# A change to a kernel

A Trainium2 kernel in raw Bass for eight cores. Each change is traced through the code before it is run; then its result is given, and at the end why.

## The inputs

From the reference program:

~~~python
kernel_name = 'mk_sandwich_d1_jaxref_1024_01be95'
def setup_inputs(seed: int = 0):
    np.random.seed(seed)
    _w = jnp.asarray
    def _L0_attn_setup():
        import jax, jax.numpy as jnp
        import numpy as np
        key = jax.random.key(seed)
        k1, k2, k3 = jax.random.split(key, 3)
        N, S, D = (8, 2048, 1024)
        x = jax.random.normal(k1, (N, S, D), dtype=jnp.float32)
        std = np.sqrt(2.0 / D).astype(np.float32)
        w_lhs = jax.random.normal(k2, (1, 1, D), dtype=jnp.float32) * std
        w_rhs = jax.random.normal(k3, (1, 1, D), dtype=jnp.float32) * std
        return {'x': x, 'w_lhs': w_lhs, 'w_rhs': w_rhs}
    _L0_attn_in = _L0_attn_setup()
    def _L0_ffn_setup():
        import jax, jax.numpy as jnp
        import numpy as np
        N_EXPERTS = 8
        TOP_K = 2
        D_MODEL = 1024
        HIDDEN = 4096
        ROUTED_H = 1024
        BATCH, SEQ = (2, 4096)
        key = jax.random.key(seed)
        ks = jax.random.split(key, 8)
        std = 0.02
        return {'x': jax.random.normal(ks[0], (BATCH, SEQ, D_MODEL), dtype=jnp.float32), 'w12': std * jax.random.normal(ks[1], (N_EXPERTS, 2 * ROUTED_H, D_MODEL), dtype=jnp.float32), 'w3': std * jax.random.normal(ks[2], (N_EXPERTS, D_MODEL, ROUTED_H), dtype=jnp.float32), 'shared_w1': std * jax.random.normal(ks[3], (HIDDEN, D_MODEL), dtype=jnp.float32), 'shared_w2': std * jax.random.normal(ks[4], (HIDDEN, D_MODEL), dtype=jnp.float32), 'shared_w3': std * jax.random.normal(ks[5], (D_MODEL, HIDDEN), dtype=jnp.float32), 'router_w': std * jax.random.normal(ks[6], (N_EXPERTS, D_MODEL), dtype=jnp.float32), 'expert_bias': jnp.zeros((N_EXPERTS,), dtype=jnp.float32)}
    _L0_ffn_in = _L0_ffn_setup()
    _d = {
        "L0_attn_x": _L0_attn_in["x"],
        "L0_attn_w_lhs": _L0_attn_in["w_lhs"],
        "L0_attn_w_rhs": _L0_attn_in["w_rhs"],
        "L0_ffn_w12": _L0_ffn_in["w12"],
        "L0_ffn_w3": _L0_ffn_in["w3"],
        "L0_ffn_shared_w1": _L0_ffn_in["shared_w1"],
        "L0_ffn_shared_w2": _L0_ffn_in["shared_w2"],
        "L0_ffn_shared_w3": _L0_ffn_in["shared_w3"],
        "L0_ffn_router_w": _L0_ffn_in["router_w"],
        "L0_ffn_expert_bias": _L0_ffn_in["expert_bias"],
    }
    _x0 = _d["L0_attn_x"]
    _d["L0_attn_x"] = jax.random.normal(jax.random.fold_in(jax.random.key(seed), 1), (8, 2048, 1024), dtype=_x0.dtype)
    del _x0
    return _d
~~~

## The kernel

This version passes the check below. Parts that the changes do not touch are left out, as marked.

~~~python
import numpy as np
import concourse.bass as bass
import concourse.mybir as mybir
from concourse.bass_utils import run_bass_kernel_spmd
F32 = mybir.dt.float32
BF16 = mybir.dt.bfloat16
I32 = mybir.dt.int32
U32 = mybir.dt.uint32
AX = mybir.AxisListType.X
ALU = mybir.AluOpType
ACT = mybir.ActivationFunctionType
P = 128
D = 1024
NCD = D // P
H_SH = 4096
NEXP = 8
RH = 1024
EPS = 1e-5
# ... lines 19 to 28 stand in the diff
        if name == set_name:
            return idx
    raise KeyError(set_name)
def build_program():
    QB = 512
    NQB = T // QB
    QT_PER_B = QB // P
    nc = bass.Bass("TRN2", target_bir_lowering=False)
    x_d = nc.dram_tensor("x", [T, D], F32, kind="ExternalInput").ap()
    wl_d = nc.dram_tensor("wl", [P, NCD], F32, kind="ExternalInput").ap()
    wr_d = nc.dram_tensor("wr", [P, NCD], F32, kind="ExternalInput").ap()
    ws_d = [nc.dram_tensor(f"ws{u}", [P, n * 3 * KB], F32, kind="ExternalInput").ap()
# ... lines 41 to 51 stand in the diff
    SB_BASE = nc.lookup_mloc(_arena).addr
    def sb_at(name, shape, dtype, off):
        fb = int(np.prod(shape[1:])) * mybir.dt.size(dtype)
        assert 0 <= off and off + fb <= ARENA_B, (name, off)
        return nc.alloc_sbuf_tensor_at(name, shape, dtype, offset=SB_BASE + off)
    a_fm = sb_at("afm", [P, NCD, T], BF16, 0)
    n1_fm = sb_at("n1fm", [P, NCD, T], BF16, 32 * KB)
    n1_tm = [sb_at(f"n1tm{i}", [P, D], BF16, (68 + 2 * i) * KB) for i in range(NT)]
    P_T = [sb_at(f"pt{b}", [P, NT, QB], BF16, (100 + 16 * b) * KB) for b in range(NQB)]
    x_off = [164, 168, 172, 192, 148, 152, 156, 160]
    x_r = [sb_at(f"xr{b}", [P, D], F32, o * KB) for b, o in enumerate(x_off)]
    sq = [sb_at(f"sq{b}", [P, NCD, P], BF16, (176 + 2 * b) * KB) for b in range(2)]
    zrow = sb_at("zrow", [P, D], BF16, 180 * KB)
    lnb = [sb_at(f"lnb{b}", [1, 512], F32, o * KB) for b, o in enumerate((182, 188))]
    negb_row = sb_at("negb", [1, T], BF16, 184 * KB)
# ... lines 67 to 73 stand in the diff
    s_w12 = [[s_all[b][n - 2][:, 0:2 * n, :].rearrange("p (n k) (c q) -> p n k c q", k=2, q=P)
              for n in (2, 3)] for b in range(2)]
    s_w3 = [[s_all[b][n - 2][:, 2 * n:3 * n, :] for n in (2, 3)] for b in range(2)]
    e_all = [sb_at(f"eall_{h}", [P, 12, KB], BF16, e_off[h]) for h in range(2)]
    e_w12 = [e_all[h][:, 0:8, :].rearrange("p (k c2) (c1 q) -> p k (c2 c1) q", k=2, q=512) for h in range(2)]
    e_w3 = [e_all[h][:, 8:12, :] for h in range(2)]
    acc = [sb_at(f"acc{i}", [P, D], F32, (116 + 4 * i) * KB) for i in range(NT)]
    xT = sb_at("xT", [P, NCD, P], BF16, 180 * KB)
    xst = sb_at("xst", [P, D], BF16, 182 * KB)
    G = sb_at("G", [P, D], BF16, 184 * KB)
    GT = sb_at("GT", [P, NCD, P], BF16, 186 * KB)
# ... lines 85 to 100 stand in the diff
    osb = [sb_at(f"osb{b}", [P, D], F32, (108 + 4 * b) * KB) for b in range(2)]
    pp = 196 * KB
    def sb_seq(name, shape, dtype):
        nonlocal pp
        t = sb_at(name, shape, dtype, pp)
        fb = int(np.prod(shape[1:])) * mybir.dt.size(dtype)
        pp += (fb + 63) // 64 * 64
        return t
    wlv = sb_seq("wlv", [P, NCD], F32)
# ... lines 110 to 115 stand in the diff
    pp = 202 * KB
    mhalf = sb_seq("mhalf", [P, 1], F32)
    onesb = sb_seq("onesb", [P, P], BF16)
# ... lines 119 to 142 stand in the diff
            self.gs = []
        def alloc(self, name, shape, dtype=F32):
            g = nc.psum_tensor(name, shape, dtype)
            h = g.__enter__()
            self.gs.append(g)
# ... lines 148 to 159 left out
    avp = [phC.alloc(f"avp{b}", [P, D], F32) for b in range(2)]
    denp = [phC.alloc(f"denp{b}", [P, 1], F32) for b in range(2)]
    logit = phC.alloc("logit", [P, 512], F32)
    tp2 = phC.alloc("tp2", [P, NCD, P], BF16)
# ... lines 164 to 166 left out
    ob = [phD.alloc(f"ob{i}", [P, 512], F32) for i in range(4)]
# ... lines 168 to 173 left out
    phE.close()
    sem_guards = []
    def mksem(name):
        g = nc.semaphore(name)
# ... lines 178 to 190 stand in the diff
    def inc(s, n=1):
        cnt[_sem_name[id(s)]] += n
        return cnt[_sem_name[id(s)]]
    def cur(s):
        return cnt[_sem_name[id(s)]]
    ops = {"sync": [], "gpsimd": [], "tensor": [], "scalar": [], "vector": []}
    def E(eng, fn, drain=False):
        ops[eng].append((fn, drain))
    def W(eng, s, v):
        E(eng, lambda e, s=s, v=v: e.wait_ge(s, v))
    def dma(eng, out_ap, in_ap, s):
        v = inc(s, 16)
        E(eng, lambda e, o=out_ap, i=in_ap, ss=s: e.dma_start(out=o, in_=i).then_inc(ss, 16))
# ... lines 204 to 210 stand in the diff
    TBL_LNEXP = _act_table_idx(nc, "natural_log_exp_and_others")
    TBL_SIG = _act_table_idx(nc, "sigmoid_and_others")
    TBL_SILU = _act_table_idx(nc, "silu_and_others")
    def load_table(idx):
        E("scalar", lambda e, idx=idx: e.add_instruction(
            mybir.InstLoadActFuncSet(name=nc.get_next_instruction_name(),
                                     act_func_set_id=idx, ins=[], outs=[])))
    load_table(TBL_LNEXP)
    waited = {}
    def wt(eng, tok):
        if tok is None:
            return
        if tok[0] == "dec":
            E(eng, lambda e: e.wait_ge(S[tok[1]], tok[2]).then_inc(S[tok[1]], -tok[2]))
        elif tok[0] == "peek":
            W(eng, S[tok[1]], tok[2])
        elif waited.get((eng, tok[0]), 0) < tok[1]:
            waited[(eng, tok[0])] = tok[1]
            W(eng, S[tok[0]], tok[1])
    def put(eng, fn, sem, drain=False):
        v = inc(S[sem])
        E(eng, lambda e: fn(e).then_inc(S[sem], 1), drain)
        return (sem, v)
    def give(eng, fn, sem):
        E(eng, lambda e: fn(e).then_inc(S[sem], 1))
    def credit(eng, sem, n=1):
        E(eng, lambda e: e.sem_inc(S[sem], n))
    def mm(out, lhsT, rhs, start, stop):
        return lambda e: e.matmul(out, lhsT, rhs, start=start, stop=stop, skip_group_check=True)
    def load(eng, out, in_, sem):
        return (sem, dma(eng, out, in_, S[sem]))
    def load_s_unit(u):
        n = S_UNITS[u]
        sl = u % 2
        dma("gpsimd", s_all[sl][n - 2][:, 0:2 * n, :],
            ws_d[u][:, 0:n * 2 * KB].rearrange("p (a b) -> p a b", b=KB), S[f"ws{sl}"])
        dma("gpsimd", s_all[sl][n - 2][:, 2 * n:3 * n, :],
            ws_d[u][:, n * 2 * KB:n * 3 * KB].rearrange("p (a b) -> p a b", b=KB), S[f"ws{sl}"])
        s_loaded[u] = (f"ws{sl}", cur(S[f"ws{sl}"]))
    def load_e_half(k, h):
        for q in range(3):
            dma("gpsimd", e_all[h][:, 4 * q:4 * q + 4, :],
                we_d[2 * k + h, :, 4 * q * KB:(4 * q + 4) * KB].rearrange("p (a b) -> p a b", b=KB),
                S[f"we{h}"])
        e_loaded[(k, h)] = (f"we{h}", cur(S[f"we{h}"]))
    s_loaded, e_loaded = {}, {}
    def V(fn, drain=True):
        E("vector", fn, drain)
    NXB = len(x_r)
    x_free, x_tok = {}, {}
    def x_load(n, buf):
        wt("sync", x_free.get(buf))
        x_tok[n] = load("sync", x_r[buf][:], x_tiled[n % NT], f"xl{buf}")
    load_table(TBL_LNEXP)
    for i in range(2):
        x_load(i, i)
    for t_, o_ in ((wlv, wl_d[:, :]), (wrv, wr_d[:, :])):
# ... lines 268 to 274 stand in the diff
        cg_tok = load("gpsimd", t_, o_, "s_cg")
    E("vector", lambda e: e.memset(mhalf[:], -0.5))
    E("vector", lambda e: e.memset(tinyv[:], 1e-30))
    E("vector", lambda e: e.memset(zrow[:], 0.0))
    z_tok = put("vector", lambda e: e.memset(zf[:], 0.0), "dve")
    wt("gpsimd", z_tok)
    wt("scalar", z_tok)
    wt("tensor", cg_tok)
    def moments(src, i, mv_):
        b = i % 2
        V(lambda e: e.bn_stats(bns[b][:, 0:6], src[:, 0:512]), False)
        V(lambda e: e.bn_stats(bns[b][:, 6:12], src[:, 512:1024]))
        V(lambda e: e.bn_aggr(mv_[:, 2 * i:2 * i + 2], bns[b][:]))
# ... lines 288 to 296 left out
    def tile(i):
        return slice(i * P, (i + 1) * P)
# ... lines 299 to 338 left out
    def ln1_bound(i):
# ... lines 340 to 352 left out
        row = lnb[blk % 2]
        brow_free[blk] = put("scalar", lambda e: e.activation(
            row[:], brow[blk % 2][:], ACT.Ln, bias=tinyv[0:1, :]), "act", drain=True)
# ... lines 356 to 379 left out
    for s in range(NT + 3):
# ... lines 381 to 394 left out
            if i % QT_PER_B == QT_PER_B - 1:
                ready += [(i // QT_PER_B, it) for it in range(i + 1)]
        for _ in range(2):
# ... lines 398 to 416 stand in the diff
        wt("tensor", exp_tok[b if g == 0 else NQB - 1])
        wt("tensor", y_free.get(g - 2))
        wt("tensor", brow_free[NQB - 1])
        for it in range(NT):
            p = P_T[b][:, it, s * P:(s + 1) * P]
            for h in range(2):
                E("tensor", mm(avp[o][:, h * 512:(h + 1) * 512], p, n1_tm[it][:, h * 512:(h + 1) * 512],
                               it == 0, it == NT - 1))
            f = mm(denp[o][:], p, onesb[:, 0:1], it == 0, it == NT - 1)
            if it == NT - 1:
                av_tok[g] = put("tensor", f, "pe")
            else:
                E("tensor", f)
    def y1(g):
        o = g % 2
        s = slice(g, g + 1)
        wt("vector", av_tok[g])
        V(lambda e: e.tensor_copy(den[:, s], denp[o][:]), False)
        moments(avp[o], g, mvy)
        V(lambda e: e.scalar_tensor_tensor(d2y[:, s], den[:, s], float(EPS), den[:, s], ALU.mult, ALU.mult))
        t = put("vector", lambda e: e.tensor_add(vey[:, s], d2y[:, s], mvy[:, 2 * g + 1:2 * g + 2]), "dve")
        ry_tok[g] = rsqrt(g, ry, vey, t)
    def y2(g):
# ... lines 440 to 442 left out
        wt("vector", x2_tok.get(g - 2))
        wt("vector", n2a_tok.get(g - 2))
        wt("vector", ry_tok[g])
        y_free[g] = x_free[g % 4] = put("vector", lambda e: e.scalar_tensor_tensor(
            x2t[o][:], avp[o][:], ry[:, s], x_r[g % 4][:], ALU.mult, ALU.add), "dve")
        V(lambda e: e.tensor_scalar(
            shift[:, s], mvy[:, 2 * g:2 * g + 1], ry[:, s], -1.0, ALU.mult, ALU.mult))
        moments(x2t[o], g, mv2)
        t = put("vector", lambda e: e.tensor_scalar(
            ve2[:, s], mv2[:, 2 * g + 1:2 * g + 2], float(EPS), None, ALU.add), "dve")
        r2_tok[g] = rsqrt(g, r2, ve2, t)
        wt("sync", y_free[g])
        x2_tok[g] = load("sync", x2s_tiled[g], x2t[o][:], f"x2{o}")
        if g + 4 < NT:
            x_load(NT + g + 4, g % 4)
    def n2a(g):
        o = g % 2
        s = slice(g, g + 1)
        wt("vector", r2_tok[g])
# ... lines 462 to 478 stand in the diff
                E("tensor", f)
        wt("vector", tp2_tok[g])
# ... lines 481 to 499 stand in the diff
        if g >= 1:
            n2a(g - 1)
        if g >= 3:
            logits(g - 3)
# ... lines 504 to 509 stand in the diff
            n2a(NT - 1)
            logits(NT - 3)
        n2t(g)
        if g == NT - 1:
            logits(NT - 2)
            logits(NT - 1)
    wt("gpsimd", av_tok[NT - 1])
    load_e_half(0, 0)
    BT, BX = 2, 3
    pair_free = [y_free[NT - 2], y_free[NT - 1]]
    bank_free = [None] * 4
# ... lines 521 to 525 left out
    state = {}
    s_done, e_done = {}, {}
    rel = []
    hooks = []
    post = {"u": None}
    def p1(u, tb, j, mid=None):
# ... lines 532 to 564 left out
        last_p1[0] = toks[1]
# ... lines 566 to 569 left out
    last_p1 = [None]
# ... lines 571 to 602 left out
    def load_regs(eng, lo_ap, hi_ap):
        wt(eng, state["tab"])
        lo, hi = regs[eng]
        E(eng, lambda e: e.reg_load(lo, lo_ap))
        E(eng, lambda e: e.reg_load(hi, hi_ap))
    def loop(eng, body):
# ... lines 609 to 613 left out
        lo, hi = regs[eng]
        def f(e):
            with e.If_lt(lo, hi):
                with e.Fori(lo, hi) as i:
                    i.min_val, i.max_val = 0, 38
                    reg["i"] = i
                    for fn, dr in inner:
                        fn(e)
                        if dr:
                            e.drain()
# ... lines 624 to 680 left out
    def expert(k, pending):
# ... lines 682 to 728 left out
        bank_free[0], bank_free[1] = ("dec", "cr_of", 1), None
        bank_free[BT], bank_free[BX] = None, ("peek", "cr_xT", 1)
# ... lines 731 to 734 left out
        dve_T()
    def expert_end(k):
        e_S2()
# ... lines 738 to 873 stand in the diff
        if i == 0:
            wt("gpsimd", e_done[(NEXP - 1, "act")])
            wt("gpsimd", ("peek", "cr_ys", 16))
            wt("gpsimd", e_done[NEXP - 1])
        wt("gpsimd", yg_free.get(b))
        for k in range(2):
# ... lines 880 to 886 stand in the diff
        if i % 2 == 0:
            wt("vector", yg_tok[i])
            V(lambda e: e.drain(), False)
            for k in range(2):
                yg_free[b] = put("vector", lambda e, k=k: e.scalar_tensor_tensor(
                    acc[i][:], yg[b][k][:], gt[k][:, i:i + 1], acc[i][:], ALU.mult, ALU.add), "dve", drain=True)
            return
        wt("scalar", yg_tok[i])
        for k in range(2):
            t = put("scalar", lambda e, k=k: e.activation(
                yg[b][k][:], yg[b][k][:], ACT.Copy, scale=gt[k][:, i:i + 1]), "act")
        wt("gpsimd", t)
        t = put("gpsimd", lambda e: e.tensor_tensor(yg[b][0][:], yg[b][0][:], yg[b][1][:], ALU.add), "pool")
        late.append((i, b, t))
    late = []
    def combine_late():
        if late:
            i, b, t = late.pop(0)
            wt("vector", t)
            V(lambda e: e.drain(), False)
            yg_free[b] = put("vector", lambda e: e.tensor_add(acc[i][:], acc[i][:], yg[b][0][:]), "dve", drain=True)
# ... lines 908 to 910 left out
        def f():
            combine_late()
            if i < NT:
                combine(i)
                if i % 2 == 0 and i + 3 < NT:
                    gather(i + 3)
        return f
    def final_stats(i):
        b = i % 2
        a = acc[i]
        V(lambda e: e.drain(), False)
# ... lines 922 to 927 left out
        state[("rstd", i)] = put("gpsimd", lambda e: e.tensor_tensor(
            rstd[:, i:i + 1], vpe[:, i:i + 1], mhalf[:], ALU.pow), "pool")
# ... lines 930 to 938 left out
    def final_out(i):
        b = i % 2
        wt("vector", state[("rstd", i)])
        V(lambda e: e.tensor_scalar(nmr[:, i:i + 1], mv[:, 2 * i:2 * i + 1], -1.0, None, ALU.mult))
        t = put("vector", lambda e: e.scalar_tensor_tensor(
            nmr[:, i:i + 1], nmr[:, i:i + 1], rstd[:, i:i + 1], shift[:, i:i + 1], ALU.mult, ALU.add), "dve")
        wt("scalar", t)
        wt("scalar", state.get(("out", i - 2)))
        t = put("scalar", lambda e: e.activation(osb[b][:], acc[i][:], ACT.Identity,
                                                 bias=nmr[:, i:i + 1], scale=rstd[:, i:i + 1]), "act")
        wt("gpsimd", t)
        wt("gpsimd", state[("x2", i)])
        state[("add", i)] = put("gpsimd", lambda e: e.tensor_tensor(
            osb[b][:], osb[b][:], x2r[i % NX2][:], ALU.add), "pool")
        wt("sync", state[("add", i)])
        state[("out", i)] = load("sync", out_tiled[i, :, :], osb[b][:], f"os{b}")
        if i + NX2 < NT:
            x2_load(i + NX2)
    pending = None
    for u in range(NSU):
# ... lines 959 to 966 stand in the diff
                tok = p1(u, tb, j, None if k is None else expert_mid)
                if before_e0:
                    dve_X()
                if k is not None:
                    expert_end(k)
                    if k + 1 < NEXP:
                        state["next_e"] = k + 1
                elif state.get("next_e") is not None:
                    k = state.pop("next_e")
                    wt("gpsimd", e_done[k - 1])
                    load_e_half(k, 0)
                    load_e_half(k, 1)
# ... lines 979 to 985 stand in the diff
                        x2_load(i)
                    hooks += [combine_hook(i) for i in range(NT + 1)]
            def pend(u=u, tb=tb, b=b, tok=tok):
                t = p2(u, tb, b, tok)
                if tb == 3:
                    s_done[u] = t
                    if u + 2 < NSU:
                        wt("gpsimd", t)
                        load_s_unit(u + 2)
            pending = pend
# ... lines 996 to 1003 stand in the diff
        wt("sync", state[("out", i)])
    with nc.Block() as block:
        def emit(eng, name):
            for f, dr in ops[name]:
                f(eng)
                if dr:
                    eng.drain()
        @block.sync
        def _(eng):
            emit(eng, "sync")
        @block.gpsimd
        def _(eng):
            emit(eng, "gpsimd")
        @block.tensor
        def _(eng):
            emit(eng, "tensor")
        @block.scalar
        def _(eng):
            emit(eng, "scalar")
        @block.vector
# ... lines 1024 to 1031 left out
    return np.ascontiguousarray(np.concatenate([a, b], axis=1))
def _prep_inputs(L0_attn_x, L0_attn_w_lhs, L0_attn_w_rhs, L0_ffn_w12, L0_ffn_w3,
                 L0_ffn_shared_w1, L0_ffn_shared_w2, L0_ffn_shared_w3,
                 L0_ffn_router_w, L0_ffn_expert_bias):
    f = lambda a: np.asarray(a, dtype=np.float32)
# ... lines 1037 to 1041 left out
    for u, n in enumerate(S_UNITS):
        s = slice(h, h + n * P)
        shared[f"ws{u}"] = _tiles(np.stack([w1[s], w2[s]]), w3s[:, s], n)
        h += n * P
    we = np.empty((2 * NEXP, P, 12 * KB), np.float32)
    for e in range(NEXP):
        for hf in range(2):
            s = slice(hf * 512, (hf + 1) * 512)
            a = np.stack([w12[e, :RH][s], w12[e, RH:][s]]).reshape(2, 512, NCD, P).transpose(3, 0, 2, 1)
            b = w3[e][:, s].T.reshape(4, P, D).transpose(1, 0, 2)
            we[2 * e + hf, :, :8 * KB] = a.reshape(P, 8 * KB)
            we[2 * e + hf, :, 8 * KB:] = b.reshape(P, 4 * KB)
# ... lines 1054 to 1065 stand in the diff
                        "rwt": rwt, "cst": cst, **shared})
    return in_maps
def kernel(L0_attn_x, L0_attn_w_lhs, L0_attn_w_rhs, L0_ffn_w12, L0_ffn_w3,
           L0_ffn_shared_w1, L0_ffn_shared_w2, L0_ffn_shared_w3,
           L0_ffn_router_w, L0_ffn_expert_bias):
    in_maps = _prep_inputs(L0_attn_x, L0_attn_w_lhs, L0_attn_w_rhs, L0_ffn_w12,
                           L0_ffn_w3, L0_ffn_shared_w1, L0_ffn_shared_w2,
                           L0_ffn_shared_w3, L0_ffn_router_w, L0_ffn_expert_bias)
    nc = build_program()
    res = run_bass_kernel_spmd(nc, in_maps, core_ids=list(range(len(in_maps))))
    return np.stack([np.asarray(r["out"], dtype=np.float32) for r in res.results])
~~~

## The check

Each version is built for the chip and then run in the instruction-level simulator with its race detector on. The run must end, and the outputs must be finite and agree with the reference within bounds. A version can fail by a data race, a semaphore race, a deadlock, NaN or inf, wrong values, a read of memory that it has not written, or a refusal by the build. The simulator fills memory that was never written with NaN and refuses most reads of bytes that still belong to an earlier tile. The race detector takes semaphore waits and drains, with what follows from them, as order. Queue order serves between TensorE's matmuls and transposes, except in the row-tile case below; on another engine it does not order a compute instruction's write after an earlier compute instruction's read, whatever the distance. It also counts as data races, when nothing orders them, two engines on one PSUM bank and 32-partition quadrant, reads included; two matmuls from different row tiles of one tiling mode into one bank and quadrant; and two Pool instructions in which different Q7 cores both read or both write the same 16 partitions, the cores being counted from each operand's start partition. A wait on an engine's compute instruction covers its earlier compute instructions. Most reads of SBUF or PSUM bytes last written under another tensor's name are refused, padding included.

## Change 1, to the kernel above

~~~diff
--- before.py
+++ after.py
@@ -19,10 +19,14 @@
 KB = 1024
 NT = 16
 T = NT * P
-S_UNITS = [2, 3, 3, 3, 3, 3, 3, 3, 3, 3, 3]
+S_UNITS = [3, 3, 3, 3, 3, 3, 3, 3, 3, 2, 3]
 NSU = len(S_UNITS)
 assert sum(S_UNITS) * P == H_SH
-XS_BLOCKS = 42
+NB = 16
+XS_BLOCKS = NEXP * NB + 2
+YS_BLOCKS = 40
+NR = 4
+NCST = 2 * NR * NEXP + NB + NEXP
 def _act_table_idx(nc, set_name):
     from concourse.hw_specs import get_activation_tables
     for idx, name in enumerate(get_activation_tables(nc.m.arch).keys()):
@@ -41,11 +45,10 @@
             for u, n in enumerate(S_UNITS)]
     we_d = nc.dram_tensor("we", [2 * NEXP, P, 12 * KB], F32, kind="ExternalInput").ap()
     rwt_d = nc.dram_tensor("rwt", [P, NCD * NEXP], F32, kind="ExternalInput").ap()
-    cst_d = nc.dram_tensor("cst", [P, 6 * P], F32, kind="ExternalInput").ap()
+    cst_d = nc.dram_tensor("cst", [P, 3 * P + NCST], F32, kind="ExternalInput").ap()
     x2s_d = nc.dram_tensor("x2s", [T, D], F32, kind="Internal").ap()
-    n2d_d = nc.dram_tensor("n2d", [T, D], BF16, kind="Internal").ap()
     xs_d = nc.dram_tensor("xs", [XS_BLOCKS * P, D], BF16, kind="Internal").ap()
-    ys_d = nc.dram_tensor("ys", [XS_BLOCKS * P, D], F32, kind="Internal").ap()
+    ys_d = nc.dram_tensor("ys", [YS_BLOCKS * P, D], F32, kind="Internal").ap()
     out_d = nc.dram_tensor("out", [T, D], F32, kind="ExternalOutput").ap()
     ARENA_B = 207 * KB
     _arena = nc.alloc_sbuf_tensor("arena0", [P, ARENA_B], mybir.dt.uint8)
@@ -67,7 +70,8 @@
     n2_t = sb_at("n2fm", [P, NCD, T], BF16, 0)
     n2_fm = [n2_t[:, c, :] for c in range(NCD)]
     x2t = [sb_at(f"x2t{b}", [P, D], F32, (176 + 4 * b) * KB) for b in range(2)]
-    n2tm = [sb_at(f"n2tm{b}", [P, D], BF16, (184 + 2 * b) * KB) for b in range(2)]
+    n2_off = [64, 66, 184, 186] + [100 + 2 * b for b in range(8)]
+    n2tm = [sb_at(f"n2tm{b}", [P, D], BF16, o * KB) for b, o in enumerate(n2_off)]
     s_off = [32 * KB, 50 * KB]
     e_off = [68 * KB, 92 * KB]
     s_all = [[sb_at(f"sall_{b}_{n}", [P, n * 3, KB], BF16, s_off[b]) for n in (2, 3)] for b in range(2)]
@@ -85,16 +89,7 @@
     sg = [sb_at(f"sg{b}", [P, 512], F32, (188 + 2 * b) * KB) for b in range(2)]
     ysb = sb_at("ysb", [P, D], F32, 192 * KB)
     SG = [[sb_at(f"SG{b}_{j}", [P, 512], BF16, (196 + 3 * b + j) * KB) for j in range(3)] for b in range(2)]
-    NSTG = 5
-    stg = [sb_at(f"stg{i}", [P, D], BF16, o * KB) for i, o in enumerate((180, 184, 186, 192, 194))]
-    rr = iter(range(16))
-    def rt(name, dtype=F32, n=P):
-        return sb_at(name, [P, n], dtype, 108 * KB + next(rr) * 512)
-    sc, vsc, mx8, ix8, ixf, E1, E2, tmp, prod, M = (
-        rt("sc"), rt("vsc"), rt("mx8"), rt("ix8", U32), rt("ixf"), rt("E1"), rt("E2"),
-        rt("tmp"), rt("prod"), rt("M", BF16))
-    cnt8, nb8, inc8, st8, one8, s12 = (rt("cnt8", n=8), rt("nb8", n=8), rt("inc8", n=8), rt("st8", n=8),
-                                       rt("one8", n=8), rt("s12", n=NT))
+    rprod, rhot = (sb_at(n, [P, P], F32, (192 * KB + i * 512)) for i, n in enumerate(("rprod", "rhot")))
     yg = [[sb_at(f"yg{b}_{k}", [P, D], F32, (68 + 8 * b + 4 * k) * KB) for k in range(2)] for b in range(3)]
     NX2 = 4
     x2r = [sb_at(f"x2r{b}", [P, D], F32, (92 + 4 * b) * KB) for b in range(NX2)]
@@ -110,6 +105,7 @@
     wrv = sb_seq("wrv", [P, NCD], F32)
     wprod = sb_seq("wprod", [P, NCD], F32)
     tinyv = sb_seq("tinyv", [P, 1], F32)
+    zf = sb_seq("zf", [P, P], F32)
     mv1 = sb_seq("mv1", [P, 2 * NT], F32)
     ve1, r1, nm1 = (sb_seq(n, [P, NT], F32) for n in ("ve1", "r1", "nm1"))
     assert pp <= 202 * KB
@@ -119,24 +115,30 @@
     idnb = sb_seq("idnb", [P, P], BF16)
     ltri = sb_seq("ltri", [P, P], BF16)
     rwt_sb = sb_seq("rwt", [P, NCD, NEXP], BF16)
-    biasr = sb_seq("biasr", [P, P], F32)
-    iotaE = sb_seq("iotaE", [P, P], F32)
-    thr = sb_seq("thr", [P, P], F32)
+    RC = NR * NEXP
+    csts = sb_seq("csts", [P, NCST], F32)
+    biasr, iotaE, thr, base0 = (csts[:, 0:RC], csts[:, RC:2 * RC], csts[:, 2 * RC:2 * RC + NB],
+                                csts[:, 2 * RC + NB:NCST])
+    sc, vsc, mx8, ixf, E1, E2, tmp, prod = (
+        sb_seq(n, [P, RC], F32) for n in ("sc", "vsc", "mx8", "ixf", "E1", "E2", "tmp", "prod"))
+    ix8 = sb_seq("ix8", [P, RC], U32)
+    M = sb_seq("M", [P, RC], BF16)
+    base, cnt8, nb8, inc8, st8, one8, delta = (
+        sb_seq(n, [P, NEXP], F32) for n in ("base", "cnt8", "nb8", "inc8", "st8", "one8", "delta"))
+    slot = [sb_seq(f"slot{k}", [P, NT], F32) for k in range(2)]
+    eF = [sb_seq(f"eF{k}", [P, NT], F32) for k in range(2)]
+    idy = [sb_seq(f"idy{k}", [P, NT], U32) for k in range(2)]
     idx = [sb_seq(f"idx{k}", [P, NT], U32) for k in range(2)]
     gt = [sb_seq(f"gate{k}", [P, NT], F32) for k in range(2)]
-    zf = sb_seq("zf", [P, P], F32)
     gs_i = sb_seq("gs_i", [P, NEXP], I32)
     ge_i = sb_seq("ge_i", [P, NEXP], I32)
-    bnst = [sb_seq(f"bnst{b}", [P, 12], F32) for b in range(2)]
+    gap_i = sb_seq("gap_i", [P, NEXP], I32)
     shift = sb_seq("shift", [P, NT], F32)
     mvy, mv2 = (sb_seq(n, [P, 2 * NT], F32) for n in ("mvy", "mv2"))
     vey, ry, d2y, ve2, r2, nm2, den = (
         sb_seq(n, [P, NT], F32) for n in ("vey", "ry", "d2y", "ve2", "r2", "nm2", "den"))
     bns = [sb_seq(f"bns{b}", [P, 12], F32) for b in range(2)]
-    mv = sb_seq("mv", [P, 2 * NT], F32)
-    vpe = sb_seq("vpe", [P, NT], F32)
-    rstd = sb_seq("rstd", [P, NT], F32)
-    nmr = sb_seq("nmr", [P, NT], F32)
+    mv, vpe, rstd, nmr, bnst = mv2, ve2, r2, nm2, bns
     assert pp <= 207 * KB - 64, f"persist overflow {pp}"
     class Ps:
         def __init__(self):
@@ -178,13 +180,13 @@
         h = g.__enter__()
         sem_guards.append(g)
         return h
-    names = ("s_c s_w s_cg s_z x20 x21 n20 n21 "
+    names = ("s_c s_w s_cg s_z x20 x21 "
              "pe act dve pool ws0 ws1 we0 we1 "
              "yg0 yg1 yg2 xr0 xr1 xr2 xr3 os0 os1 "
              "cr_ha cr_hb cr_h1a cr_h2a cr_h1b cr_h2b cr_sa cr_sb cr_tp cr_gt cr_o cr_of "
              "cr_xp cr_xT cr_xl cr_xf cr_y cr_ys").split()
     names += [f"xl{i}" for i in range(8)]
-    names += [f"sg{i}" for i in range(NSTG)] + [f"sct{i}" for i in range(NSTG)]
+    names += [f"sct{i}" for i in range(len(n2tm))]
     S = {n: mksem(n) for n in names}
     cnt = {n: 0 for n in names}
     _sem_name = {id(S[n]): n for n in names}
@@ -204,7 +206,6 @@
         return v
     x_tiled = x_d.rearrange("(n p) d -> n p d", p=P)
     x2s_tiled = x2s_d.rearrange("(n p) d -> n p d", p=P)
-    n2d_tiled = n2d_d.rearrange("(n p) d -> n p d", p=P)
     xs_z = xs_d.rearrange("(n p) d -> p n d", p=P)
     ys_z = ys_d.rearrange("(n p) (a d) -> p n a d", p=P, d=P)
     out_tiled = out_d.rearrange("(n p) d -> n p d", p=P)
@@ -268,7 +269,7 @@
         w_tok = load("sync", t_[:], o_, "s_w")
     for i in range(2, NXB):
         x_load(i, i)
-    for t_, o_ in ((biasr, cst_d[:, 3 * P:4 * P]), (iotaE, cst_d[:, 4 * P:5 * P]), (thr, cst_d[:, 5 * P:6 * P])):
+    for t_, o_ in ((csts, cst_d[:, 3 * P:3 * P + NCST]), (base, cst_d[:, 3 * P + NCST - NEXP:3 * P + NCST])):
         c_tok = load("sync", t_[:], o_, "s_c")
     for t_, o_ in ((idnb[:], cst_d[:, P:2 * P]), (onesb[:], cst_d[:, 0:P]), (ltri[:], cst_d[:, 2 * P:3 * P]),
                    (rwt_sb[:].rearrange("p c e -> p (c e)"), rwt_d[:, :])):
@@ -398,19 +399,19 @@
             if ready:
                 scores(*ready.pop(0))
         if s == NT - 1:
-            for z in range(3):
-                wt("sync", z_tok)
-                dma("sync", xs_z[:, z * 14:(z + 1) * 14, :],
-                    zrow[:].rearrange("p (o d) -> p o d", o=1).to_broadcast([P, 14, D]), S["s_z"])
-            for z in range(32, XS_BLOCKS):
-                dma("sync", ys_z[:, z], zf[:].rearrange("p (a d) -> p a d", a=1).to_broadcast([P, NCD, P]), S["s_z"])
+            wt("scalar", z_tok)
+            for z in range(XS_BLOCKS // 13):
+                dma("scalar", xs_z[:, z * 13:(z + 1) * 13, :],
+                    zrow[:].rearrange("p (o d) -> p o d", o=1).to_broadcast([P, 13, D]), S["s_z"])
+            for z in range(32, YS_BLOCKS):
+                dma("scalar", ys_z[:, z], zf[:].rearrange("p (a d) -> p a d", a=1).to_broadcast([P, NCD, P]), S["s_z"])
     exps()
     for g in ready:
         scores(*g)
         exps()
     z_done = ("s_z", cur(S["s_z"]))
-    av_tok, den_tok, y_free, ry_tok, r2_tok, x2_tok, n2s_tok, n2a_tok, tp2_tok, n2_tok, logit_tok = (
-        {}, {}, {}, {}, {}, {}, {}, {}, {}, {}, {})
+    av_tok, den_tok, y_free, ry_tok, r2_tok, x2_tok, n2a_tok, tp2_tok, n2_tok, logit_tok = (
+        {}, {}, {}, {}, {}, {}, {}, {}, {}, {})
     def av(g):
         b, s = g // QT_PER_B, g % QT_PER_B
         o = g % 2
@@ -462,17 +463,18 @@
         t = put("vector", lambda e: e.tensor_scalar(
             nm2[:, s], mv2[:, 2 * g:2 * g + 1], r2[:, s], -1.0, ALU.mult, ALU.mult), "dve")
         wt("scalar", t)
-        wt("scalar", n2s_tok.get(g - 2))
-        wt("scalar", tp2_tok.get(g - 2))
+        buf = g % 12
+        if g == 4:
+            wt("scalar", av_tok[3])
+        if g >= 12:
+            wt("scalar", sct[g - 12])
         n2a_tok[g] = put("scalar", lambda e: e.activation(
-            n2tm[o][:], x2t[o][:], ACT.Identity, bias=nm2[:, s], scale=r2[:, s]), "act")
-        wt("sync", n2a_tok[g])
-        n2s_tok[g] = load("sync", n2d_tiled[g], n2tm[o][:], f"n2{o}")
+            n2tm[buf][:], x2t[o][:], ACT.Identity, bias=nm2[:, s], scale=r2[:, s]), "act")
     def n2t(g):
         wt("tensor", n2a_tok[g])
         wt("tensor", n2_tok.get(g - 1))
         for c in range(NCD):
-            f = lambda e, c=c: e.transpose(tp2[:, c, :], n2tm[g % 2][:, c * P:(c + 1) * P], idnb[:])
+            f = lambda e, c=c: e.transpose(tp2[:, c, :], n2tm[g % 12][:, c * P:(c + 1) * P], idnb[:])
             if c == NCD - 1:
                 tp2_tok[g] = put("tensor", f, "pe")
             else:
@@ -481,19 +483,84 @@
         n2_tok[g] = put("vector", lambda e: e.tensor_copy(n2_t[:, :, tile(g)], tp2[:]), "dve")
     def logits(g):
         wt("tensor", n2_tok[g])
+        wt("tensor", pos_free.get(g // NR - 1))
         for c in range(NCD):
-            f = mm(logit[:, g * NEXP:(g + 1) * NEXP], n2_fm[c][:, tile(g)], rwt_sb[:, c, :], c == 0, c == NCD - 1)
+            f = mm(logit[:, (g % NR) * NEXP:(g % NR + 1) * NEXP], n2_fm[c][:, tile(g)], rwt_sb[:, c, :], c == 0, c == NCD - 1)
             if c == NCD - 1:
                 logit_tok[g] = put("tensor", f, "pe")
             else:
                 E("tensor", f)
+    pos_free, pos_tok, idx_tok, sct = {}, {}, {}, {}
+    RPOS = 128
+    def e3(t, n=NEXP):
+        return t[:].rearrange("p (i e) -> p i e", e=n)
+    def over(t, n):
+        return t[:].rearrange("p (o e) -> p o e", o=1).to_broadcast([P, n, NEXP])
+    def route_a(q):
+        wt("scalar", logit_tok[NR * q + NR - 1])
+        wt("scalar", idx_tok.get(q - 1))
+        t = put("scalar", lambda e: e.activation(sc[:], logit[:, 0:RC], ACT.Sigmoid), "act")
+        wt("vector", t)
+        wt("vector", c_tok)
+        V(lambda e: e.tensor_add(vsc[:], sc[:], biasr))
+        for i in range(NR):
+            s = slice(i * NEXP, (i + 1) * NEXP)
+            E("vector", lambda e, s=s: e.max(mx8[:, s], vsc[:, s]), i == NR - 1)
+        for i in range(NR):
+            s = slice(i * NEXP, (i + 1) * NEXP)
+            E("vector", lambda e, s=s: e.max_index(ix8[:, s], mx8[:, s], vsc[:, s]), i == NR - 1)
+        V(lambda e: e.tensor_copy(ixf[:], ix8[:]))
+        for k, Ek in enumerate((E1, E2)):
+            best = e3(ixf)[:, :, k:k + 1]
+            V(lambda e, Ek=Ek, best=best: e.tensor_tensor(
+                e3(Ek), iotaE.rearrange("p (i e) -> p i e", e=NEXP), best.to_broadcast([P, NR, NEXP]), ALU.is_equal),
+              k == 1)
+        tm = put("vector", lambda e: e.tensor_add(M[:], E1[:], E2[:]), "dve")
+        wt("tensor", tm)
+        E("tensor", mm(logit[:, RPOS:RPOS + RC], ltri[:], M[:], True, False))
+        for i in range(NR):
+            n = NR - i
+            f = mm(logit[:, RPOS + (i + 1) * NEXP:RPOS + (NR + 1) * NEXP].rearrange("p (i e) -> p i e", e=NEXP),
+                   onesb[:], M[:, i * NEXP:(i + 1) * NEXP].rearrange("p (o e) -> p o e", o=1).to_broadcast([P, n, NEXP]),
+                   False, i == NR - 1)
+            if i == NR - 1:
+                pos_tok[q] = put("tensor", f, "pe")
+            else:
+                E("tensor", f)
+        for k, Ek in enumerate((E1, E2)):
+            V(lambda e, Ek=Ek: e.tensor_mul(prod[:], Ek[:], sc[:]))
+            V(lambda e, k=k: e.reduce_sum(gt[k][:, NR * q:NR * q + NR], e3(prod), axis=AX), False)
+            E("vector", lambda e, k=k: e.tensor_copy(eF[k][:, NR * q:NR * q + NR],
+                                                     e3(ixf)[:, :, k:k + 1].rearrange("p i o -> p (i o)")), True)
+    def route_b(q):
+        cols = slice(NR * q, NR * q + NR)
+        wt("vector", pos_tok[q])
+        V(lambda e: e.tensor_tensor(
+            e3(tmp), logit[:, RPOS:RPOS + RC].rearrange("p (i e) -> p i e", e=NEXP), over(base, NR), ALU.add))
+        pos_free[q] = put("vector", lambda e: e.tensor_add(
+            base[:], base[:], logit[:, RPOS + RC:RPOS + RC + NEXP]), "dve")
+        for k, Ek in enumerate((E1, E2)):
+            V(lambda e, Ek=Ek: e.tensor_mul(prod[:], Ek[:], tmp[:]))
+            V(lambda e, k=k: e.reduce_sum(slot[k][:, cols], e3(prod), axis=AX))
+            idx_tok[q] = put("vector", lambda e, k=k: e.tensor_copy(idx[k][:, cols], slot[k][:, cols]), "dve")
+    def scatter(i):
+        b = i % 12
+        wt("gpsimd", idx_tok[i // NR])
+        wt("gpsimd", n2a_tok[i])
+        wt("gpsimd", z_done)
+        for k in range(2):
+            v = inc(S[f"sct{b}"], 16)
+            E("gpsimd", lambda e, k=k: e.indirect_dma_start(
+                out=xs_d[:, :], out_offset=bass.IndirectOffsetOnAxis(ap=idx[k][:, i:i + 1], axis=0),
+                in_=n2tm[b][:], in_offset=None).then_inc(S[f"sct{b}"], 16))
+        sct[i] = (f"sct{b}", v)
     for g in range(4):
         x_load(NT + g, g)
     wt("gpsimd", mm_s[0])
     load_s_unit(0)
-    load_s_unit(1)
     wt("vector", z_done)
     wt("scalar", z_done)
+    load_table(TBL_SIG)
     for g in range(NT):
         av(g)
         y1(g)
@@ -504,6 +571,13 @@
         if g >= 2:
             n2t(g - 2)
         y2(g)
+        q, s = divmod(g - 6, NR)
+        if q >= 0 and s == 0:
+            route_a(q)
+        if q >= 0 and s == 1:
+            route_b(q)
+        if g >= 7:
+            scatter(g - 7)
     load_table(TBL_SILU)
     def n2_turn(g):
         if g == NT - 2:
@@ -738,136 +812,90 @@
         act_out()
         rel.append(lambda t: e_done.__setitem__(k, t))
         rel_act.append(lambda t: e_done.__setitem__((k, "act"), t))
-    pos = ob[BX]
-    def r_scores():
-        wt("scalar", logit_tok[NT - 1])
+    def r_last():
         load_table(TBL_SIG)
-        state["sc"] = put("scalar", lambda e: e.activation(sc[:], logit[:, 0:P], ACT.Sigmoid), "act")
+        route_a(NT // NR - 1)
         load_table(TBL_SILU)
         credit("scalar", "cr_ys", 16)
-    stg_tok = {}
-    def stage_rows():
-        for s in ("x20", "x21", "n20", "n21"):
-            wt("sync", (s, cur(S[s])))
-        wt("sync", n2_tok[NT - 1])
-        for i in range(NSTG):
-            stg_tok[i] = load("sync", stg[i][:], n2d_tiled[i, :, :], f"sg{i}")
-    def e3(t, n=NEXP):
-        return t[:].rearrange("p (i e) -> p i e", e=n)
-    def r_best(lo, hi):
-        def f():
-            if lo == 0:
-                wt("vector", state["sc"])
-                wt("vector", c_tok)
-                V(lambda e: e.tensor_add(vsc[:], sc[:], biasr[:]))
-            for i in range(lo, hi):
-                s = slice(i * NEXP, (i + 1) * NEXP)
-                E("vector", lambda e, s=s: e.max(mx8[:, s], vsc[:, s]))
-            V(lambda e: e.drain(), False)
-            for i in range(lo, hi):
-                s = slice(i * NEXP, (i + 1) * NEXP)
-                E("vector", lambda e, s=s: e.max_index(ix8[:, s], mx8[:, s], vsc[:, s]))
-            V(lambda e: e.drain(), False)
-        return f
-    def r_hot():
-        V(lambda e: e.tensor_copy(ixf[:], ix8[:]))
-        for k, Ek in enumerate((E1, E2)):
-            V(lambda e, k=k, Ek=Ek: e.tensor_tensor(
-                e3(Ek), e3(iotaE), e3(ixf)[:, :, k:k + 1].to_broadcast([P, NT, NEXP]), ALU.is_equal))
-        tm = put("vector", lambda e: e.tensor_add(M[:], E1[:], E2[:]), "dve", drain=True)
-        wt("tensor", tm)
-        E("tensor", mm(pos[:, 0:P], ltri[:], M[:], True, False))
-        for i in range(NT):
-            n = NT - i
-            f = mm(pos[:, (i + 1) * NEXP:(NT + 1) * NEXP].rearrange("p (i e) -> p i e", e=NEXP), onesb[:],
-                   M[:, i * NEXP:(i + 1) * NEXP].rearrange("p (o e) -> p o e", o=1).to_broadcast([P, n, NEXP]),
-                   False, i == NT - 1)
-            if i == NT - 1:
-                state["pos"] = put("tensor", f, "pe")
-            else:
-                E("tensor", f)
     def r_blocks():
-        wt("vector", state["pos"])
-        V(lambda e: e.tensor_copy(cnt8[:], pos[:, P:P + NEXP]))
+        bank_free[BT] = pos_free[NT // NR - 1]
+        bank_free[BX] = n2_tok[NT - 1]
+        V(lambda e: e.drain(), False)
+        V(lambda e: e.tensor_sub(cnt8[:], base[:], base0))
         V(lambda e: e.tensor_tensor(
-            prod[:].rearrange("p (e k) -> p e k", k=NT),
-            cnt8[:].rearrange("p (e o) -> p e o", o=1).to_broadcast([P, NEXP, NT]),
-            thr[:].rearrange("p (e k) -> p e k", k=NT), ALU.is_gt))
-        V(lambda e: e.reduce_sum(nb8[:], prod[:].rearrange("p (e k) -> p e k", k=NT), axis=AX))
-        V(lambda e: e.tensor_scalar(nb8[:], nb8[:], 1.0, None, ALU.max))
+            rprod[:].rearrange("p (e k) -> p e k", k=NB),
+            cnt8[:].rearrange("p (e o) -> p e o", o=1).to_broadcast([P, NEXP, NB]),
+            thr.rearrange("p (o k) -> p o k", o=1).to_broadcast([P, NEXP, NB]), ALU.is_gt))
+        V(lambda e: e.reduce_sum(nb8[:], rprod[:].rearrange("p (e k) -> p e k", k=NB), axis=AX))
+        V(lambda e: e.tensor_scalar(nb8[:], nb8[:], 1.0, None, ALU.max), False)
         V(lambda e: e.memset(one8[:], 1.0))
-        V(lambda e: e.tensor_tensor_scan(inc8[:], one8[:], nb8[:], 0.0, ALU.mult, ALU.add))
-        V(lambda e: e.tensor_sub(st8[:], inc8[:], nb8[:]))
+        V(lambda e: e.tensor_tensor_scan(inc8[:], one8[:], nb8[:], 0.0, ALU.mult, ALU.add), False)
+        V(lambda e: e.tensor_scalar(gap_i[:], nb8[:], -1.0, float(NB), ALU.mult, ALU.add))
+        V(lambda e: e.tensor_sub(st8[:], inc8[:], nb8[:]), False)
         V(lambda e: e.tensor_copy(ge_i[:], inc8[:]))
         state["tab"] = put("vector", lambda e: e.tensor_copy(gs_i[:], st8[:]), "dve", drain=True)
-    def r_slots():
-        V(lambda e: e.tensor_scalar(st8[:], st8[:], float(P), None, ALU.mult))
-        t = put("vector", lambda e: e.tensor_tensor(
-            e3(tmp), e3(pos[:, 0:P]) if False else pos[:, 0:P].rearrange("p (i e) -> p i e", e=NEXP),
-            st8[:].rearrange("p (o e) -> p o e", o=1).to_broadcast([P, NT, NEXP]), ALU.add), "dve", drain=True)
-        bank_free[BX] = t
-        for k, Ek in enumerate((E1, E2)):
-            V(lambda e, Ek=Ek: e.tensor_mul(prod[:], Ek[:], tmp[:]))
-            V(lambda e: e.reduce_sum(s12[:], e3(prod), axis=AX))
-            state[f"idx{k}"] = put("vector", lambda e, k=k: e.tensor_copy(idx[k][:], s12[:]), "dve", drain=True)
-        wt("gpsimd", state["idx1"])
-        load_e_half(0, 1)
-    def r_gates():
-        for k, Ek in enumerate((E1, E2)):
-            V(lambda e, Ek=Ek: e.tensor_mul(prod[:], Ek[:], sc[:]))
-            V(lambda e, k=k: e.reduce_sum(gt[k][:], e3(prod), axis=AX))
-    def scatter(lo, hi):
-        def f():
-            if lo == 0:
-                for k in range(2):
-                    wt("gpsimd", state[f"idx{k}"])
-                W("gpsimd", S["s_z"], cur(S["s_z"]))
-            for i in range(lo, hi):
-                b = i % NSTG
-                wt("gpsimd", stg_tok[i])
-                for k in range(2):
-                    v = inc(S[f"sct{b}"], 16)
-                    E("gpsimd", lambda e, i=i, b=b, k=k: e.indirect_dma_start(
-                        out=xs_d[:, :], out_offset=bass.IndirectOffsetOnAxis(ap=idx[k][:, i:i + 1], axis=0),
-                        in_=stg[b][:], in_offset=None).then_inc(S[f"sct{b}"], 16))
-                sct[b] = (f"sct{b}", v)
-                if i + NSTG < NT:
-                    wt("sync", sct[b])
-                    stg_tok[i + NSTG] = load("sync", stg[b][:], n2d_tiled[i + NSTG, :, :], f"sg{b}")
-            if hi == NT:
-                blocks_begin()
-        return f
-    def paced(f, n=1):
-        def g():
-            wt("gpsimd", last_p1[0])
-            f()
-        return g
+    def r_out():
+        V(lambda e: e.scalar_tensor_tensor(delta[:], st8[:], float(P), base0, ALU.mult, ALU.subtract))
+        for k in range(2):
+            V(lambda e, k=k: e.tensor_tensor(
+                e3(rhot), iotaE[:, 0:NEXP].rearrange("p (o e) -> p o e", o=1).to_broadcast([P, NT, NEXP]),
+                eF[k][:].rearrange("p (i o) -> p i o", o=1).to_broadcast([P, NT, NEXP]), ALU.is_equal))
+            V(lambda e: e.tensor_tensor(e3(rprod), e3(rhot), over(delta, NT), ALU.mult))
+            V(lambda e: e.reduce_sum(vpe[:], e3(rprod), axis=AX))
+            state["idy"] = put("vector", lambda e, k=k: e.tensor_add(idy[k][:], vpe[:], slot[k][:]), "dve", drain=True)
     def blocks_begin():
-        for b in range(NSTG):
-            wt("sync", sct[b])
+        for i in range(4, NT):
+            wt("sync", sct[i])
+        load_regs("sync", gs_i[0:1, 0:1], ge_i[0:1, NEXP - 1:NEXP])
+        ends = [nc.alloc_register(nc.sync.engine, f"end{k}") for k in range(NEXP - 1)]
+        gaps = [nc.alloc_register(nc.sync.engine, f"gap{k}") for k in range(NEXP - 1)]
+        row, past = (nc.alloc_register(nc.sync.engine, n) for n in ("row", "past"))
+        for k in range(NEXP - 1):
+            E("sync", lambda e, k=k: e.reg_load(ends[k], ge_i[0:1, k:k + 1]))
+            E("sync", lambda e, k=k: e.reg_load(gaps[k], gap_i[0:1, k:k + 1]))
+        def rows(block):
+            def f(e):
+                g = block()
+                e.reg_mov(row, g)
+                for k in range(NEXP - 1):
+                    e.reg_alu(past, g, ends[k], op=ALU.is_ge)
+                    e.reg_alu(past, past, gaps[k], op=ALU.mult)
+                    e.reg_add(row, row, past)
+                r = e.snap(row, min_val=0, max_val=XS_BLOCKS - 1)
+                e.dma_start(out=xst[:], in_=xs_d[bass.ts(r, P), :]).then_inc(S["cr_xl"], 16)
+            E("sync", f)
+        ahead = nc.alloc_register(nc.sync.engine, "ahead")
         E("sync", lambda e: e.dma_start(out=xst[:], in_=xs_d[0:P, :]).then_inc(S["cr_xl"], 16))
         wt("sync", ("dec", "cr_xf", 1))
-        E("sync", lambda e: e.dma_start(out=xst[:], in_=xs_d[P:2 * P, :]).then_inc(S["cr_xl"], 16))
-        load_regs("sync", gs_i[0:1, 0:1], ge_i[0:1, NEXP - 1:NEXP])
+        E("sync", lambda e: e.reg_mov(ahead, 1))
+        rows(lambda: ahead)
         def sp_turn(i):
             wt("sync", ("dec", "cr_xf", 1))
-            E("sync", lambda e: e.dma_start(out=xst[:], in_=xs_d[bass.ts(i() + 2, P), :]).then_inc(S["cr_xl"], 16))
+            E("sync", lambda e: e.reg_add(ahead, ahead, 1))
+            rows(lambda: ahead)
             wt("sync", ("dec", "cr_y", 2))
             credit("sync", "cr_of")
             E("sync", lambda e: e.dma_start(out=ys_d[bass.ts(i(), P), :], in_=ysb[:]).then_inc(S["cr_ys"], 16))
         loop("sync", sp_turn)
-    sct = {}
-    def first_rows(i):
-        def g():
-            n2_turn(i)
-            if i == NT - 1:
-                r_scores()
-                stage_rows()
-        return g
-    hooks += [first_rows(NT - 2), first_rows(NT - 1)]
-    hooks += [r_best(0, 8), r_best(8, 16), r_hot, r_gates, r_blocks, r_slots]
-    for lo, hi in ((0, 2), (2, 3), (3, 5), (5, 6), (6, 8), (8, 9), (9, 11), (11, 12), (12, 14), (14, 15), (15, 16)):
-        hooks.append(paced(scatter(lo, hi)))
+    def then(*fs):
+        def f():
+            for g, a in fs:
+                g(*a)
+        return f
+    def e0_load():
+        for i in range(4, 12):
+            wt("gpsimd", sct[i])
+        load_e_half(0, 1)
+    def s1_load():
+        for i in (12, 13):
+            wt("gpsimd", sct[i])
+        load_s_unit(1)
+    hooks += [then((n2_turn, (NT - 2,)), (scatter, (9,))),
+              then((n2_turn, (NT - 1,)), (scatter, (10,))),
+              then((r_last, ()), (scatter, (11,))),
+              then((route_b, (NT // NR - 1,)), (r_blocks, ()), (scatter, (12,)), (e0_load, ())),
+              then((r_out, ()), (scatter, (13,))),
+              then((scatter, (14,)), (scatter, (15,)), (blocks_begin, ()), (s1_load, ()))]
     yg_tok, yg_free = {}, {}
     def gather(i):
         b = i % 3
@@ -880,7 +908,7 @@
             v = inc(S[f"yg{b}"], 16)
             E("gpsimd", lambda e, k=k: e.indirect_dma_start(
                 out=yg[b][k][:], out_offset=None, in_=ys_d[:, :],
-                in_offset=bass.IndirectOffsetOnAxis(ap=idx[k][:, i:i + 1], axis=0)).then_inc(S[f"yg{b}"], 16))
+                in_offset=bass.IndirectOffsetOnAxis(ap=idy[k][:, i:i + 1], axis=0)).then_inc(S[f"yg{b}"], 16))
         yg_tok[i] = (f"yg{b}", v)
     def combine(i):
         b = i % 3
@@ -959,8 +987,8 @@
         for tb in range(4):
             b = nblk[0] % 2
             for j in range(S_UNITS[u]):
-                k = u - 2 if j == 0 and tb == 0 and 2 <= u < NEXP + 2 else None
-                before_e0 = u == 1 and tb == 3 and j == S_UNITS[1] - 1
+                k = u - 1 if j == 0 and tb == 0 and 1 <= u <= NEXP else None
+                before_e0 = u == 0 and tb == 3 and j == S_UNITS[0] - 1
                 if before_e0:
                     wt("tensor", bank_free[BX])
                     e_X()
@@ -979,7 +1007,7 @@
                 if j == 0 and pending is not None:
                     pending()
                     pending = None
-                if u == NSU - 2 and tb == 0 and j == 1:
+                if u == NEXP and tb == 0 and j == 1:
                     for i in range(3):
                         gather(i)
                     for i in range(NX2):
@@ -996,8 +1024,8 @@
             nblk[0] += 1
         if u == 0:
             banks[:] = [0, 1, 2, 3]
-        if 1 <= u <= NEXP:
-            expert(u - 1, pending)
+        if u < NEXP:
+            expert(u, pending)
             pending = None
     pending()
     for i in (NT - 2, NT - 1):
@@ -1054,12 +1082,13 @@
     rwt = np.ascontiguousarray(f(L0_ffn_router_w).reshape(NEXP, NCD, P).transpose(2, 1, 0).reshape(P, NCD * NEXP))
     wl = np.ascontiguousarray(f(L0_attn_w_lhs).reshape(NCD, P).T)
     wr = np.ascontiguousarray(f(L0_attn_w_rhs).reshape(NCD, P).T)
-    bias = np.tile(f(L0_ffn_expert_bias).reshape(1, NEXP), (P, NT))
+    bias = np.tile(f(L0_ffn_expert_bias).reshape(1, NEXP), (P, NR))
     ones = np.ones((P, P), np.float32)
-    ltri = np.triu(ones, 1)
-    iota = np.tile(np.arange(NEXP, dtype=np.float32), (P, NT))
-    thr = np.tile(np.arange(NT, dtype=np.float32) * P, (P, NEXP))
-    cst = np.ascontiguousarray(np.concatenate([ones, np.eye(P, dtype=np.float32), ltri, bias, iota, thr], axis=1))
+    iota = np.tile(np.arange(NEXP, dtype=np.float32), (P, NR))
+    thr = np.tile(np.arange(NB, dtype=np.float32) * P, (P, 1))
+    base = np.tile(np.arange(NEXP, dtype=np.float32) * (NB * P), (P, 1))
+    cst = np.ascontiguousarray(np.concatenate(
+        [ones, np.eye(P, dtype=np.float32), np.triu(ones, 1), bias, iota, thr, base], axis=1))
     in_maps = []
     for i in range(x.shape[0]):
         in_maps.append({"x": np.ascontiguousarray(x[i]), "wl": wl, "wr": wr, "we": we,
~~~

### Trace

1. Hunks in order.
- `S_UNITS` becomes 3,...,3,2,3; `XS_BLOCKS`=130, `YS_BLOCKS`=40, `NR`=4, `NCST`=88; `n2d` goes.
- `n2tm` becomes 12 buffers at 64, 66, 184, 186 and 100..114 KiB; `stg` and the routing tiles at 108 KiB go; `rprod`, `rhot` sit at 192 KiB.
- `zf` moves below 202 KiB; the persistent area is rebuilt; `mv, vpe, rstd, nmr, bnst` become aliases.
- Semaphores `n20 n21 sg*` go; `sct` grows to `sct0..11`. Constants reload; zero fills move to the scalar queue.
- `n2a`, `n2t`, `logits` re-index; `route_a`, `route_b`, `scatter` join the main loop.
- `stage_rows` and its waits go; `r_blocks`, `r_out`, `blocks_begin` and the hooks are rewritten; gathers use `idy`; experts start one unit earlier; host constants match.

2. Space. From 202 KiB: 64+3*256+128=960; `csts` 384 gives 1344; eight `RC` tiles 2368; `ix8`, `M` 2560; seven small 3008; `slot`, `eF`, `idy`, `idx`, `gt` 640 gives 3648; three int tiles 3840; `shift` 3904; `mvy, mv2` 4160; seven 4608; `bns` 4736. The limit is 5056. It fits. `zf` shares bytes with `SG`, but `wt("vector", z_done)` and `wt("scalar", z_done)` end its DMA reads first.

3. Units. 10*3+2=32 blocks, times 128 is 4096. Unit 9 has n=2 in slot 1, `s_all[1][0]`. Unit 0 fills 32-50 KiB after `mm_s[0]`. Closed.

4. Are the `n2tm` buffers free? g=0,1 use 64-68 KiB, beyond `n1_fm`. g=4 writes 100 KiB, in `P_T[0]`, last read by `av(3)`; `wt("scalar", av_tok[3])` closes it. g=12 reuses buffer 0 after `sct[0]`. The tensor read in `n2t(0)` precedes `pos_tok[0]`, which precedes `idx_tok[0]`, for which `scatter(0)` waits. Closed for both readers.

5. Routing order. g=6: `logits(3)`, then `route_a(0)`. g=7: `logits(4)`, `n2t(5)`, `route_b(0)`, `scatter(0)`. Does `logits(4)` miss its guard? `pos_free.get(0)` is still None when it is traced. The sigmoid's read of columns 0-31 is covered, since the tensor queue waited for `tm` in `route_a(0)`. The vector read of columns 128.. in `route_b(0)` comes after `wt("vector", tp2_tok[5])`, and that transpose follows `logits(4)` on TensorE. So the matmul ends before the read. Its start flag clears bits and not data, as the Trainium skill's PSUM page states, so the positions survive. `logits(5)` sees `pos_free[0]`. g=11 and g=15 repeat the shape.

6. Position sum. `ltri` with start writes 128..159. For i=0 the ones matmul covers blocks 1..4, n=4; block 4 (160..167) has clear bits and is overwritten; i=3 covers block 4 only. Block 4 is the count of all four tiles. `base` is read for `tmp`, drained, then increased. Correct.

7. Vector scratch. `M` is rewritten in `route_a(q)` after `pos_tok[q-1]`. `sc` is rewritten after `idx_tok[q-1]`, later than its last vector reader. `prod`: the undrained gate sum is followed by a drained copy before the next multiply. `ixf` and `slot` have drains between write and read, and `scatter` waits for `idx_tok` before it reads `idx`. Closed.

8. Last trips. Hook 0: `n2a(15)` waits `sct[3]`, set at g=10. Hook 2: `route_a(3)` after `logits(15)`. Hook 3: `route_b(3)`, `scatter(12)`, then `e0_load` waits for `sct[4..11]`; half 1 is 92-116 KiB, exactly over buffers 4-11. Hook 5: `s1_load` waits for `sct[12]`, `sct[13]`; unit 1 is 50-68 KiB, over buffers 0 and 1. Tensor reads of these precede `pos_tok[3]`, hence `idx_tok[3]`, which gpsimd waited for. Unit 0 offers twelve `p1` calls and there are six hooks; the hook-popping lines are left out, but one per call suffices.

9. Block rows. Start blocks are e*16. `row` adds 16-nb[k] for each k with g >= ends[k]. g=0 gives 0. The over-read g=total+1 gives 113+nb[7], at most 129, inside 130 blocks. Total is at most 39, inside 40. `delta`=st8*128-e*2048 turns `slot` into the dense `ys` row. `ahead` is 1, then i+2. Values agree.

10. `r_blocks` scratch: `rprod` at 192 KiB lies on `x_r[3]`, last read on vector in `y2(15)`; `ysb` there is reached only after `dve_X`, which follows `r_out` on vector. The leading drain covers `base`. `vpe` is `ve2`; `r2_tok[15]` was awaited in `n2a(15)`. Closed.

11. Banks. `BT` gets `pos_free[3]` and `BX` gets `n2_tok[15]`, set in hook 3, before `before_e0` quotes `bank_free[BX]` and before `banks[:]` widens.

12. Removed waits. `stage_rows` waited for x20 and x21. `xst` at 182 KiB and `xT` at 180 KiB lie on `x2t[1]`, which the DMA of `x2_tok[15]` reads. `blocks_begin` waits for `sct` and `tab`; `sct[15]` covers `n2a(15)`, the scalar reader, and not the DMA. Does another wait cover it? `acc[15]` is at 176 KiB on `x2t[0]`, read by the DMA of `x2_tok[14]`, and unit 0 writes it. In the passing code no printed wait orders that write either: the vector's routing waits do not lead back to `stage_rows`. So a left-out line around 521-602 must hold a wait for x20. Whether it names x21 too, and stands before the vector produces `tab`, cannot be read. If it does, `load_regs("sync", ...)`, ahead of the first `xst` load, inherits it.

13. Gathers move to u=8, tb=0, j=1, after `expert_end(7)` at j=0; `e_done[7]` exists. Seventeen combine hooks fit in the remaining calls (10+8+12). The zero fills are 10*13=130 blocks and ys 32..39; scatters wait for `z_done`.

14. Weighing. Routing, indices, space and buffer reuse close. The riskiest new access is the first `xst` DMA over `x2t[1]`: no printed wait was found that closes it. If nothing else orders it, the outcome is a data race. The forecast leans narrowly to a pass.

Verdict before the run: it passes the check (chance of passing: 57 in 100).

### Result

The version passed the check.

## Why change 1 passed

A near version failed with a data race:

~~~text
RaceCondition: Single-core race (core 0)
WRITE(n2tm0_82) without proper synchronization with prior op WRITE(sall_1_3_97) that updates ws1 to 32, but this WRITE only waited on ws1 >= 0. The prior op is SDMA packets on SWDGE queue 0 (qPoolDynamic) engines 0,1,2,3,4,5,6,7,8,9,10,11,12,13,14,15 (#7 on engine 0).
Prior Instruction I-539 :  PL DMACopy out=[dt.bfloat16@sall_1_3_97_set+6144:[[9216, 128], [1, 3072]]] in=[dt.float32@ws1_set+6144:[[9216, 128], [1, 3072]]] queue=qPoolDynamic mode=Copy oob_is_err=True cce_op=AluOpType.bypass single_packet=False ant_dge_precooked=False  update:S[ws1]+=16
[cut]
~~~

From that version to this one:

~~~diff
--- before.py
+++ after.py
@@ -559,5 +559,4 @@
     wt("gpsimd", mm_s[0])
     load_s_unit(0)
-    load_s_unit(1)
     wt("vector", z_done)
     wt("scalar", z_done)
@@ -888,4 +887,8 @@
             wt("gpsimd", sct[i])
         load_e_half(0, 1)
+    def s1_load():
+        for i in (12, 13):
+            wt("gpsimd", sct[i])
+        load_s_unit(1)
     hooks += [then((n2_turn, (NT - 2,)), (scatter, (9,))),
               then((n2_turn, (NT - 1,)), (scatter, (10,))),
@@ -893,5 +896,5 @@
               then((route_b, (NT // NR - 1,)), (r_blocks, ()), (scatter, (12,)), (e0_load, ())),
               then((r_out, ()), (scatter, (13,))),
-              then((scatter, (14,)), (scatter, (15,)), (blocks_begin, ()))]
+              then((scatter, (14,)), (scatter, (15,)), (blocks_begin, ()), (s1_load, ()))]
     yg_tok, yg_free = {}, {}
     def gather(i):
~~~

The easiest place to break is 64 to 68 KiB. `n2_off` puts `n2tm[0]` and `n2tm[1]` at 64 and 66 KiB. The three-block unit in slot 1, `s_all[1][1]`, starts at 50 KiB and takes 9 rows of 1024 bf16 values, 18 KiB, so it ends at 68 KiB.

In the near version `load_s_unit(1)` stood right after `load_s_unit(0)`, before the first `n2a`. Its second DMA, at element 6144 of `sall_1_3`, fills 62 to 68 KiB and brings `ws1` to 32. The message names that DMA and a write of `n2tm0` that waited only on `ws1 >= 0`; the writer is likely the activation of `n2a(0)`. The order was wrong as well as unguarded: the buffers are needed until tile 13 is scattered.

The passing version drops the early load. `s1_load` runs in the last hook, and `for i in (12, 13): wt("gpsimd", sct[i])` waits for the last scatters out of buffers 0 and 1 (12 % 12 and 13 % 12). The transposes of those tiles precede `pos_tok[3]`, hence `idx_tok[3]`, for which the same Pool queue waited in `scatter(12)`.

The rule comes from the message: two writes to the same bytes, one by a DMA and one by another engine, need a wait between them. A DMA has landed only at its full semaphore count, says the Trainium skill's DMA page.

On a chip. No chip run of this version is shown, and a pass in the simulator leaves that open.

The trace in hindsight. The forecast was right. Step 8 decided it: unit 1 is "50-68 KiB, over buffers 0 and 1", behind `sct[12]` and `sct[13]`; step 4 covers the earlier reuse of the buffers.

False in step 8: half 1 is "exactly over buffers 4-11". Half 1 spans 92 to 116 KiB, the buffers only 100 to 116. The conclusion stands.

Step 12 rested on left-out lines and a guess about waits for `x20` and `x21`. The pass settles that the checker found `xst` and `xT` ordered after the `x2t[1]` DMA, but not by which line. Step 14 therefore named as riskiest an access for which the trace had found no closing line, while the near version's failure lay at the access step 8 had closed. Step 8's hook popping also rested on left-out lines.

To carry over. When staging buffers are laid inside a weight slot, compute the byte span of the largest unit in that slot, and check that its prefetch is issued after waits on the last reader of each overlapped buffer.
